# A change to a kernel

A Trainium2 kernel in Tile for eight cores. Each change is traced through the code before it is run; then its result is given, and at the end why.

## The reference

~~~python
import numpy as np
import jax
import jax.numpy as jnp
def _softmax(x, axis=-1):
    return jax.nn.softmax(x, axis=axis)
def _gelu(x):
    return jax.nn.gelu(x, approximate=True)
def _silu(x):
    return jax.nn.silu(x)
def _sigmoid(x):
    return jax.nn.sigmoid(x)
def _layernorm(x, axis=-1, eps=1e-05):
    m = jnp.mean(x, axis=axis, keepdims=True)
    v = jnp.var(x, axis=axis, keepdims=True)
    return (x - m) / jnp.sqrt(v + eps)
def _scatter_add(tgt, idx, src, axis=0):
    return tgt.at[idx].add(src)
def _segment_sum(src, seg, n):
    return jax.ops.segment_sum(src, seg, n)
kernel_name = 'mk_sandwich_d1_jaxref_r4_15874d'
def setup_float32(seed: int=0):
    np.random.seed(seed)
    _w = jnp.asarray
    def _L0_attn_setup():
        import jax, jax.numpy as jnp
        import numpy as np
        import math
        D_MODEL = 1024
        NUM_HEADS = 32
        NUM_KV_HEADS = 8
        HEAD_DIM = D_MODEL // NUM_HEADS
        GROUP = NUM_HEADS // NUM_KV_HEADS
        SEQ_LEN = 512
        BATCH = 2
        ROPE_THETA = 10000.0
        def apply_rope(x, start_pos=0):
            b, h, s, hd = x.shape
            inv_freq = 1.0 / ROPE_THETA ** (jnp.arange(0, hd, 2, dtype=jnp.float32) / hd)
            pos = jnp.arange(start_pos, start_pos + s, dtype=jnp.float32)
            ang = pos[:, None] * inv_freq[None, :]
            cos = jnp.cos(ang).astype(x.dtype)
            sin = jnp.sin(ang).astype(x.dtype)
            xr = x[..., 0::2]
            xi = x[..., 1::2]
            out_r = xr * cos - xi * sin
            out_i = xr * sin + xi * cos
            return jnp.stack([out_r, out_i], axis=-1).reshape(b, h, s, hd)
        key = jax.random.key(0)
        ks = jax.random.split(key, 5)
        qkv_dim = HEAD_DIM * (NUM_HEADS + 2 * NUM_KV_HEADS)
        scale = 1.0 / math.sqrt(D_MODEL)
        return {'x': jax.random.normal(ks[0], (BATCH, SEQ_LEN, D_MODEL), jnp.float32), 'w_qkv': jax.random.normal(ks[1], (qkv_dim, D_MODEL), jnp.float32) * scale, 'b_qkv': jax.random.normal(ks[2], (qkv_dim,), jnp.float32) * 0.01, 'w_o': jax.random.normal(ks[3], (D_MODEL, D_MODEL), jnp.float32) * scale, 'b_o': jax.random.normal(ks[4], (D_MODEL,), jnp.float32) * 0.01}
    _L0_attn_in = _L0_attn_setup()
    def _L0_ffn_setup():
        import jax, jax.numpy as jnp
        import numpy as np
        B, S, D_IN, D_OUT = (2, 512, 1024, 1024)
        E, K, R = (8, 2, 16)
        SCALING = 32.0 / 16.0
        key = jax.random.key(0)
        ks = jax.random.split(key, 6)
        x = jax.random.normal(ks[0], (B, S, D_IN), dtype=jnp.float32)
        gate_w = jax.random.normal(ks[1], (E, D_IN), dtype=jnp.float32) * 0.02
        base_w = jax.random.normal(ks[2], (D_OUT, D_IN), dtype=jnp.float32) * 0.02
        base_b = jax.random.normal(ks[3], (D_OUT,), dtype=jnp.float32) * 0.02
        lora_A = jax.random.normal(ks[4], (E, R, D_IN), dtype=jnp.float32) * 0.02
        lora_B = jax.random.normal(ks[5], (E, D_OUT, R), dtype=jnp.float32) * 0.02
        return {'x': x, 'gate_w': gate_w, 'base_w': base_w, 'base_b': base_b, 'lora_A': lora_A, 'lora_B': lora_B}
    _L0_ffn_in = _L0_ffn_setup()
    _d = {'L0_attn_x': _L0_attn_in['x'], 'L0_attn_w_qkv': _L0_attn_in['w_qkv'], 'L0_attn_b_qkv': _L0_attn_in['b_qkv'], 'L0_attn_w_o': _L0_attn_in['w_o'], 'L0_attn_b_o': _L0_attn_in['b_o'], 'L0_ffn_gate_w': _L0_ffn_in['gate_w'], 'L0_ffn_base_w': _L0_ffn_in['base_w'], 'L0_ffn_base_b': _L0_ffn_in['base_b'], 'L0_ffn_lora_A': _L0_ffn_in['lora_A'], 'L0_ffn_lora_B': _L0_ffn_in['lora_B']}
    _x0 = _d['L0_attn_x']
    _d['L0_attn_x'] = jax.random.normal(jax.random.fold_in(jax.random.key(0), 1), (4, 512, 1024), dtype=_x0.dtype)
    del _x0
    return _d
def reference_float32(L0_attn_x, L0_attn_w_qkv, L0_attn_b_qkv, L0_attn_w_o, L0_attn_b_o, L0_ffn_gate_w, L0_ffn_base_w, L0_ffn_base_b, L0_ffn_lora_A, L0_ffn_lora_B):
    def _L0_attn_ref(x, w_qkv, b_qkv, w_o, b_o):
        import jax, jax.numpy as jnp
        import numpy as np
        import math
        D_MODEL = 1024
        NUM_HEADS = 32
        NUM_KV_HEADS = 8
        HEAD_DIM = D_MODEL // NUM_HEADS
        GROUP = NUM_HEADS // NUM_KV_HEADS
        SEQ_LEN = 512
        BATCH = 2
        ROPE_THETA = 10000.0
        def apply_rope(x, start_pos=0):
            b, h, s, hd = x.shape
            inv_freq = 1.0 / ROPE_THETA ** (jnp.arange(0, hd, 2, dtype=jnp.float32) / hd)
            pos = jnp.arange(start_pos, start_pos + s, dtype=jnp.float32)
            ang = pos[:, None] * inv_freq[None, :]
            cos = jnp.cos(ang).astype(x.dtype)
            sin = jnp.sin(ang).astype(x.dtype)
            xr = x[..., 0::2]
            xi = x[..., 1::2]
            out_r = xr * cos - xi * sin
            out_i = xr * sin + xi * cos
            return jnp.stack([out_r, out_i], axis=-1).reshape(b, h, s, hd)
        bs, seq_len, d_model = x.shape
        qkv = x @ w_qkv.T + b_qkv
        q_dim = NUM_HEADS * HEAD_DIM
        kv_dim = NUM_KV_HEADS * HEAD_DIM
        q, k, v = jnp.split(qkv, [q_dim, q_dim + kv_dim], axis=-1)
        q = q.reshape(bs, seq_len, NUM_HEADS, HEAD_DIM).transpose(0, 2, 1, 3)
        k = k.reshape(bs, seq_len, NUM_KV_HEADS, HEAD_DIM).transpose(0, 2, 1, 3)
        v = v.reshape(bs, seq_len, NUM_KV_HEADS, HEAD_DIM).transpose(0, 2, 1, 3)
        q = apply_rope(q, 0)
        k = apply_rope(k, 0)
        k = jnp.repeat(k, GROUP, axis=1)
        v = jnp.repeat(v, GROUP, axis=1)
        scores = jnp.einsum('bhqd,bhkd->bhqk', q, k) / math.sqrt(HEAD_DIM)
        causal = jnp.tril(jnp.ones((seq_len, seq_len), dtype=bool))
        scores = jnp.where(causal[None, None, :, :], scores, jnp.float32(-1e+20))
        attn = jax.nn.softmax(scores, axis=-1)
        out = jnp.einsum('bhqk,bhkd->bhqd', attn, v)
        out = out.transpose(0, 2, 1, 3).reshape(bs, seq_len, d_model)
        return out @ w_o.T + b_o
    def _L0_ffn_ref(x, gate_w, base_w, base_b, lora_A, lora_B):
        import jax, jax.numpy as jnp
        import numpy as np
        B, S, D_IN, D_OUT = (2, 512, 1024, 1024)
        E, K, R = (8, 2, 16)
        SCALING = 32.0 / 16.0
        gate_logits = jnp.einsum('bsd,ed->bse', x, gate_w)
        weights, selected = jax.lax.top_k(gate_logits, K)
        weights = jax.nn.softmax(weights.astype(jnp.float32), axis=2).astype(x.dtype)
        result = jnp.einsum('bsd,od->bso', x, base_w) + base_b
        w_full = jnp.sum(jax.nn.one_hot(selected, E, dtype=x.dtype) * weights[..., None], axis=2)
        low = jnp.einsum('bsd,erd->ebsr', x, lora_A)
        lora_out = jnp.einsum('ebsr,eor,bse->bso', low, lora_B, w_full)
        result = result + SCALING * lora_out
        return result
    x = L0_attn_x
    x = x + _layernorm(_L0_attn_ref(_layernorm(x, axis=-1), L0_attn_w_qkv, L0_attn_b_qkv, L0_attn_w_o, L0_attn_b_o), axis=-1)
    x = x + _layernorm(_L0_ffn_ref(_layernorm(x, axis=-1), L0_ffn_gate_w, L0_ffn_base_w, L0_ffn_base_b, L0_ffn_lora_A, L0_ffn_lora_B), axis=-1)
    return x
_drawn_inputs = setup_float32
def setup_float32(seed=0):
    import zlib
    import numpy as np
    out = dict(_drawn_inputs(seed))
    spreads = {}
    factors = {'L0_ffn_base_b': 3.351}
    for name, (base, spread) in spreads.items():
        noise = np.random.default_rng([zlib.crc32(name.encode()), seed]).standard_normal(out[name].shape)
        drawn = base * np.exp(spread * noise) if base else spread * noise
        out[name] = jnp.asarray(drawn.astype(out[name].dtype))
    for name, factor in factors.items():
        out[name] = (out[name] * factor).astype(out[name].dtype)
    return out
def setup_inputs():
    return {k: jnp.asarray(v).astype(jnp.bfloat16) for k, v in setup_float32(0).items()}
def reference(**inputs):
    out = reference_float32(**{k: v.astype(jnp.float32) for k, v in inputs.items()})
    return jax.tree.map(lambda v: v.astype(jnp.bfloat16), out)
~~~

## The kernel

This version passes the check below.

~~~python
import math
from contextlib import ExitStack
import ml_dtypes
import numpy as np
import concourse.bass as bass
import concourse.tile as tile
from concourse import mybir
from concourse.kernels.custom_comms.operand import DstId, remote_transfer
from concourse.libnrt import (
    PhysicalAddress,
    get_dma_mask_from_physical,
    logical_to_physical_core_id,
)
BF = mybir.dt.bfloat16
F32 = mybir.dt.float32
ACT = mybir.ActivationFunctionType
ALU = mybir.AluOpType
AX = mybir.AxisListType
GROUPS = [list(range(8))]
EPS = 1e-5
def input_shard_spec():
    return {
        "L0_attn_x": (("core_a", "core_b"), None, None),
        "L0_attn_w_o": (("core_a", "core_b", "hbm"), None),
        "L0_ffn_base_w": (("core_a", "core_b", "hbm"), None),
        "L0_ffn_lora_A": (("core_a", "core_b", "hbm"), None, None),
        "L0_ffn_lora_B": (None, ("core_a", "core_b", "hbm"), None),
    }
def _consts():
    p = np.arange(128)
    t = np.arange(512)
    inv = 1.0 / 10000.0 ** (np.arange(0, 32, 2, dtype=np.float32) / 32)
    ang = t[None, :].astype(np.float32) * inv[(p % 32) // 2][:, None]
    cos = np.cos(ang)
    sin = np.sin(ang) * np.where(p % 2 == 0, -1.0, 1.0)[:, None]
    perm = np.zeros((128, 128), np.float32)
    perm[p ^ 1, p] = 1.0
    ident = np.eye(128, dtype=np.float32)
    keep = np.where(p[None, :] >= p[:, None], 3e38, 0.0)
    mask = np.zeros((128, 512), np.float32)
    mask[:, 384:] = np.where(p[None, :] > p[:, None], -1e30, 0.0)
    negsel = np.zeros((128, 128), np.float32)
    negsel[p % 32 == 0, :] = -1.0
    blk = (p[:, None] // 32 == np.arange(4)[None, :]).astype(np.float32)
    ones = np.ones((128, 128), np.float32)
    first = np.concatenate([ident, perm, ones], 1)
    second = np.concatenate([cos, sin, keep, keep, blk, negsel, mask], 1)
    return np.concatenate([first, second], 1).astype(ml_dtypes.bfloat16)
C_ID, C_PERM, C_ONE, C_COS, C_SIN, C_KEEP, C_BLK, C_SEL, C_MASK, C_END = np.cumsum(
    [0, 128, 128, 128, 512, 512, 256, 4, 128, 512]
).tolist()
SAFE = 29.0
def kernel(tc, ins, outs):
    nc = tc.nc
    out = outs[0]
    x = ins["L0_attn_x"]
    w_qkv, b_qkv = ins["L0_attn_w_qkv"], ins["L0_attn_b_qkv"]
    w_o, b_o = ins["L0_attn_w_o"], ins["L0_attn_b_o"]
    gate_w = ins["L0_ffn_gate_w"]
    base_w, base_b = ins["L0_ffn_base_w"], ins["L0_ffn_base_b"]
    lora_A, lora_B = ins["L0_ffn_lora_A"], ins["L0_ffn_lora_B"]
    scale = 1.0 / math.sqrt(32.0)
    of = out.rearrange("b s d -> (b s) d")
    ctab = nc.inline_tensor(_consts(), name="ctab")
    hs_sp = nc.sync.partition_id() % 2
    hs_act = nc.scalar.partition_id() % 2
    with (
        tc.sbuf_pool(name="sb", bufs=1) as sb,
        tc.psum_pool(name="ps", bufs=2) as ps,
        nc.allow_low_precision("bf16 intermediates"),
        nc.allow_non_contiguous_dma("small weights"),
        ExitStack() as es,
        ExitStack() as early,
    ):
        ea = early.enter_context(tc.sbuf_pool(name="ea", bufs=1))
        wk = early.enter_context(tc.sbuf_pool(name="wk", bufs=2))
        nc.scalar.preload_act_table_set("natural_log_exp_and_others")
        xs = ea.tile([128, 4, 1024], BF, name="xs")
        ct = sb.tile([128, C_END], BF, name="ct")
        wq = ea.tile([128, 6, 1024], BF, name="wq")
        wor = ea.tile([128, 1024], BF, name="wor")
        wbs = ea.tile([128, 1024], BF, name="wbs")
        las = ea.tile([16, 1024], BF, name="las")
        lbs = ea.tile([128, 8, 16], BF, name="lbs")
        gws = ea.tile([8, 1024], BF, name="gws")
        brq = ea.tile([1, 768], BF, name="brq")
        brow = ea.tile([1, 512], BF, name="brow")
        borow = sb.tile([1, 2, 1024], BF, name="borow")
        xo = sb.tile([128, 2, 1024], BF, name="xo")
        def load_x(t):
            nc.sync.dma_start(out=xs[:, t, :], in_=x[0, t * 128 : (t + 1) * 128, :])
        nc.scalar.dma_start(out=ct[:, 0:C_COS], in_=ctab[:, 0:C_COS])
        for t in range(4):
            load_x(t)
        for i in range(2):
            nc.scalar.dma_start(
                out=wq[:, 4 + i, :],
                in_=w_qkv[bass.ds(hs_act * 128 + 1024 + 256 * i, 128), :],
            )
        def load_q(g):
            rows = w_qkv[bass.ds(hs_sp * 512, 512), :]
            nc.sync.dma_start(
                out=wq[:, g, :],
                in_=rows.rearrange("(j g d) i -> g j d i", j=4, g=4)[g],
            )
        load_q(0)
        nc.scalar.dma_start(out=ct[:, C_COS:], in_=ctab[:, C_COS:])
        nc.scalar.dma_start(
            out=brq[:, 0:512], in_=b_qkv[bass.ds(hs_act * 512, 512)].unsqueeze(0)
        )
        for i in range(2):
            nc.scalar.dma_start(
                out=brq[:, 512 + 128 * i : 640 + 128 * i],
                in_=b_qkv[bass.ds(hs_act * 128 + 1024 + 256 * i, 128)].unsqueeze(0),
            )
        for g in range(1, 4):
            load_q(g)
        nc.sync.dma_start(out=wor[:], in_=w_o[:, :])
        nc.sync.dma_start(out=wbs[:], in_=base_w[:, :])
        nc.sync.dma_start(out=las[:], in_=lora_A[0, :, :])
        nc.sync.dma_start(out=gws[:], in_=gate_w[:, :])
        nc.sync.dma_start(out=lbs[:], in_=lora_B[:, :, :].rearrange("e o r -> o e r"))
        nc.sync.dma_start(out=borow[:, 0, :], in_=b_o[:].unsqueeze(0))
        nc.sync.dma_start(out=borow[:, 1, :], in_=base_b[:].unsqueeze(0))
        for t in range(2):
            nc.sync.dma_start(
                out=xo[:, t, :], in_=x[0, bass.ds(hs_sp * 256 + t * 128, 128), :]
            )
        ident = ct[:, C_ID : C_ID + 128]
        one128 = ct[0:1, C_ONE : C_ONE + 128]
        expo = sb.tile([128, 2], F32, name="expo")
        nc.gpsimd.memset(expo[:, 0:1], -0.5)
        nc.gpsimd.memset(expo[:, 1:2], -1.0)
        mT = ea.tile([128, 4, 512], BF, name="mT")
        nc.gpsimd.memset(mT[:], 0.0)
        mpad = ea.tile([128, 4, 128], BF, name="mpad")
        nc.gpsimd.memset(mpad[:], 0.0)
        iota = sb.tile([128, 8], F32, name="iota")
        nc.gpsimd.iota(
            iota[:], pattern=[[1, 8]], base=0, channel_multiplier=0,
            allow_small_or_imprecise_dtypes=True,
        )
        nc.gpsimd.tensor_copy(
            out=brow[:].rearrange("p (g j d) -> p g j d", j=4, g=4),
            in_=brq[:, 0:512].rearrange("p (j g d) -> p g j d", j=4, g=4),
        )
        wos = ea.tile([128, 2, 4, 128], BF, name="wos")
        for a in range(2):
            nc.gpsimd.tensor_copy(
                out=wos[:, a, :, :].rearrange("p g (j d) -> p g j d", j=4),
                in_=wor[:, a * 512 : (a + 1) * 512].rearrange(
                    "p (j g d) -> p g j d", j=4, g=4
                ),
            )
        pack_o = ea.tile([128, 1024], BF, name="pack_o")
        pack_f = ea.tile([128, 1280], BF, name="pack_f")
        ag_o = sb.tile([128, 8, 1024], BF, name="ag_o")
        ag_f = sb.tile([128, 8, 1280], BF, name="ag_f")
        xa = [sb.tile([128, 2, 256], BF, name=f"xa{g}") for g in range(4)]
        gath = [sb.tile([128, 7, 1024], BF, name=f"gath{t}") for t in range(2)]
        cc = es.enter_context(
            tc.collective(
                replica_groups=GROUPS,
                shared_outs=[ag_o[:], ag_f[:]]
                + [a[:] for a in xa]
                + [a[:] for a in gath],
                sems=8,
            )
        )
        s_ago, s_agf = cc.sems[0:2]
        s_xa, s_out = cc.sems[2:6], cc.sems[6:8]
        def mm(o, l, r, start=True, stop=True):
            nc.tensor.matmul(o, l, r, start=start, stop=stop, skip_group_check=True)
        def ln_stats(halves, name):
            st = wk.tile([128, 2, 6], F32, name="st_" + name)
            for i, h in enumerate(halves):
                nc.vector.bn_stats(out=st[:, i, :], in_=h)
            mv = wk.tile([128, 2], F32, name="mv_" + name)
            nc.vector.bn_aggr(out=mv[:], in_=st[:].rearrange("p a b -> p (a b)"))
            rs = wk.tile([128, 2], F32, name="rs_" + name)
            nc.gpsimd.tensor_scalar_add(rs[:, 0:1], mv[:, 1:2], EPS)
            nc.gpsimd.tensor_tensor(
                out=rs[:, 1:2], in0=rs[:, 0:1], in1=expo[:, 0:1], op=ALU.pow
            )
            return mv[:, 0:1], rs[:, 1:2]
        xT = ea.tile([128, 8, 512], BF, name="xT")
        for t in range(4):
            mean, rstd = ln_stats([xs[:, t, 0:512], xs[:, t, 512:1024]], "ln1")
            xl = wk.tile([128, 1024], BF, name="xl")
            nc.vector.tensor_scalar(
                out=xl[:], in0=xs[:, t, :], scalar1=mean, scalar2=rstd,
                op0=ALU.subtract, op1=ALU.mult,
            )
            pt = ps.tile([128, 8, 128], BF, name="pt", tag="t")
            for kt in range(8):
                nc.tensor.transpose(
                    pt[:, kt, :], xl[:, kt * 128 : (kt + 1) * 128], ident
                )
            if t % 2:
                nc.scalar.copy(out=xT[:, :, t * 128 : (t + 1) * 128], in_=pt[:])
            else:
                nc.vector.tensor_copy(out=xT[:, :, t * 128 : (t + 1) * 128], in_=pt[:])
        wqT = [ea.tile([128, 8, 128], BF, name=f"wqT{i}") for i in range(6)]
        def turn(src, dst, eng):
            pt = ps.tile([128, 8, 128], BF, name="pt", tag="t")
            for kt in range(8):
                nc.tensor.transpose(pt[:, kt, :], src(kt), ident)
            if eng == "act":
                nc.scalar.copy(out=dst, in_=pt[:])
            else:
                nc.vector.tensor_copy(out=dst, in_=pt[:])
        def turn_q(i, eng):
            turn(lambda kt: wq[:, i, kt * 128 : (kt + 1) * 128], wqT[i][:], eng)
        for i in (4, 0, 5):
            turn_q(i, "act")
        pb = ps.tile([128, 5], F32, name="pb", tag="o")
        one1 = ct[0:1, C_ONE : C_ONE + 1]
        for g in range(4):
            mm(pb[:, g : g + 1], brow[:, g * 128 : (g + 1) * 128], one1)
        mm(pb[:, 4:5], brq[:, 512:640], one1)
        bcol = sb.tile([128, 5], F32, name="bcol")
        nc.vector.tensor_copy(out=bcol[:], in_=pb[:])
        qk = [ea.tile([128, 512], BF, name=f"qk{g}") for g in range(5)]
        sq = [ea.tile([128, 512], BF, name=f"sq{g}") for g in range(5)]
        cosT, sinT = ct[:, C_COS : C_COS + 512], ct[:, C_SIN : C_SIN + 512]
        def project(g, eng):
            pq = ps.tile([128, 512], F32, name="pq", tag="t")
            for kt in range(8):
                mm(pq[:], wqT[g][:, kt, :], xT[:, kt, :], kt == 0, kt == 7)
            qb = wk.tile([128, 512], BF, name="qb")
            if eng == "act":
                nc.scalar.activation(
                    out=qb[:], in_=pq[:], func=ACT.Identity, bias=bcol[:, g : g + 1]
                )
            else:
                nc.vector.tensor_scalar(
                    out=qb[:], in0=pq[:], scalar1=bcol[:, g : g + 1], scalar2=None,
                    op0=ALU.add,
                )
            pr = ps.tile([128, 512], F32, name="pr", tag="t")
            mm(pr[:], ct[:, C_PERM : C_PERM + 128], qb[:])
            nc.gpsimd.tensor_mul(out=sq[g][:], in0=qb[:], in1=qb[:])
            t1 = wk.tile([128, 512], BF, name="t1")
            nc.vector.tensor_mul(out=t1[:], in0=qb[:], in1=cosT)
            t2 = wk.tile([128, 512], BF, name="t2")
            nc.vector.tensor_mul(out=t2[:], in0=pr[:], in1=sinT)
            nc.vector.tensor_add(out=qk[g][:], in0=t1[:], in1=t2[:])
        project(4, "act")
        project(0, "act")
        vs = ea.tile([128, 4, 128], BF, name="vs")
        pv = ps.tile([128, 4, 128], F32, name="pv", tag="o")
        for t in range(4):
            mm(pv[:, t, :], one128, brq[:, 640:768], True, False)
            for kt in range(8):
                mm(
                    pv[:, t, :], xT[:, kt, t * 128 : (t + 1) * 128], wqT[5][:, kt, :],
                    False, kt == 7,
                )
        nc.vector.tensor_copy(out=vs[:], in_=pv[:])
        kT = qk[4]
        aT = [ea.tile([128, 2, 256], BF, name=f"aT{g}") for g in range(4)]
        def row_max(g):
            m32 = wk.tile([128, 4, 4], F32, name="m32")
            for qt in range(4):
                w = (qt + 1) * 128
                for j in range(4):
                    js = slice(32 * j, 32 * j + 32)
                    s = ps.tile([128, 512], F32, name="s", tag="t")
                    mm(s[:, 0:w], qk[g][js, qt * 128 : w], kT[js, 0:w])
                    junk = wk.tile([128, 512], BF, name="junk")
                    nc.vector.tensor_tensor_reduce(
                        out=junk[:, 0:w], in0=s[:, 0:w],
                        in1=ct[:, C_MASK + 512 - w : C_MASK + 512],
                        scale=1.0, scalar=-3e38, op0=ALU.add, op1=ALU.max,
                        accum_out=m32[:, qt, j : j + 1],
                    )
            nc.gpsimd.tensor_copy(
                out=mpad[:].rearrange("p q (j r) -> p q j r", j=4)[:, :, :, 0],
                in_=m32[:],
            )
            pm = ps.tile([128, 512], BF, name="pm", tag="t")
            for qt in range(4):
                nc.tensor.transpose(
                    pm[:, qt * 128 : (qt + 1) * 128], mpad[:, qt, :], ident
                )
            nc.vector.tensor_copy(out=mT[:, g, :], in_=pm[:])
        def attend(g, use_max):
            po = ps.tile([128, 512], F32, name="po", tag="o")
            pz = ps.tile([128, 512], F32, name="pz", tag="o")
            for kt in range(4):
                q0 = kt * 128
                w = 512 - q0
                for jp in range(2):
                    st = ps.tile([128, 2, 512], F32, name="st", tag="big")
                    for jj in range(2):
                        j = jp * 2 + jj
                        js = slice(32 * j, 32 * j + 32)
                        mm(
                            st[:, jj, 0:w], kT[js, q0 : q0 + 128], qk[g][js, q0:512],
                            True, not use_max,
                        )
                        if use_max:
                            mm(
                                st[:, jj, 0:w], ct[js, C_SEL : C_SEL + 128],
                                mT[js, g, q0:512], False, True,
                            )
                    pT = wk.tile([128, 2, 512], BF, name="pT", bufs=6)
                    nc.scalar.activation(
                        out=pT[:, :, 0:w], in_=st[:, :, 0:w], func=ACT.Exp, scale=scale
                    )
                    nc.vector.tensor_tensor(
                        out=pT[:, :, 0:128], in0=pT[:, :, 0:128],
                        in1=ct[:, C_KEEP : C_KEEP + 256].rearrange(
                            "p (a b) -> p a b", a=2
                        ),
                        op=ALU.min,
                    )
                    for jj in range(2):
                        j = jp * 2 + jj
                        js = slice(32 * j, 32 * j + 32)
                        mm(po[js, q0:512], vs[:, kt, js], pT[:, jj, 0:w], kt == 0, kt == 3)
                        mm(
                            pz[js, q0:512], ct[:, C_ONE : C_ONE + 32], pT[:, jj, 0:w],
                            kt == 0, kt == 3,
                        )
            zs = wk.tile([128, 512], F32, name="zs", bufs=1)
            nc.vector.tensor_copy(out=zs[:], in_=pz[:])
            rz = wk.tile([128, 512], F32, name="rz", bufs=1)
            nc.gpsimd.tensor_tensor(
                out=rz[:], in0=zs[:], in1=expo[:, 1:2].to_broadcast([128, 512]),
                op=ALU.pow,
            )
            nc.vector.tensor_mul(
                out=aT[g][:].rearrange("p h t -> p (h t)"), in0=po[:], in1=rz[:]
            )
        turn(
            lambda i: wos[:, i // 4, i % 4, :],
            pack_o[:].rearrange("p (a b) -> p a b", a=8), "dve",
        )
        cc.remote_dma_broadcast_einops(
            ag_o[:], pack_o[:], remote_sem=s_ago, repeat="R p f -> S p R f"
        )
        turn(
            lambda kt: wbs[:, kt * 128 : (kt + 1) * 128],
            pack_f[:, 0:1024].rearrange("p (a b) -> p a b", a=8), "dve",
        )
        pt = ps.tile([128, 8, 128], BF, name="pt", tag="t")
        for kt in range(8):
            nc.tensor.transpose(
                pt[:, 0, kt * 16 : (kt + 1) * 16],
                las[:, kt * 128 : (kt + 1) * 128], ident[0:16, 0:16],
            )
            nc.tensor.transpose(
                pt[:, 2, kt * 8 : (kt + 1) * 8],
                gws[:, kt * 128 : (kt + 1) * 128], ident[0:8, 0:8],
            )
        nc.tensor.transpose(pt[:, 1, :], lbs[:].rearrange("p e r -> p (e r)"), ident)
        nc.vector.tensor_copy(
            out=pack_f[:, 1024:1280], in_=pt[:, 0:2, :].rearrange("p a b -> p (a b)")
        )
        gT = sb.tile([128, 8, 8], BF, name="gT")
        nc.vector.tensor_copy(
            out=gT[:].rearrange("p a b -> p (a b)"), in_=pt[:, 2, 0:64]
        )
        cc.remote_dma_broadcast_einops(
            ag_f[:], pack_f[:], remote_sem=s_agf, repeat="R p f -> S p R f"
        )
        cc.wait_inc(s_ago, 16, acquire=[ag_o[:]])
        cc.wait_inc(s_agf, 16, acquire=[ag_f[:]])
        attend(0, False)
        for g in range(1, 4):
            turn_q(g, "dve")
            project(g, "dve")
        pn = ps.tile([128, 5, 4, 4], F32, name="pn", tag="t")
        for g in range(5):
            for t in range(4):
                mm(
                    pn[:, g, t, :], sq[g][:, t * 128 : (t + 1) * 128],
                    ct[:, C_BLK : C_BLK + 4],
                )
        n2 = sb.tile([128, 2], BF, name="n2")
        nc.vector.tensor_reduce(
            out=n2[:, 0:1], in_=pn[:, 0:4, :, :].rearrange("p a b c -> p (a b c)"),
            axis=AX.X, op=ALU.max,
        )
        nc.vector.tensor_reduce(
            out=n2[:, 1:2], in_=pn[:, 4, :, :].rearrange("p b c -> p (b c)"),
            axis=AX.X, op=ALU.max,
        )
        pn2 = ps.tile([1, 2, 128], BF, name="pn2", tag="t")
        for i in range(2):
            nc.tensor.transpose(pn2[:, i, :], n2[:, i : i + 1], ident)
        nm = sb.tile([1, 2], F32, name="nm")
        nc.vector.tensor_reduce(out=nm[:], in_=pn2[:], axis=AX.X, op=ALU.max)
        bound = sb.tile([1, 1], F32, name="bound")
        nc.vector.tensor_mul(out=bound[:], in0=nm[:, 0:1], in1=nm[:, 1:2])
        flag = sb.tile([1, 1], mybir.dt.int32, name="flag")
        nc.vector.tensor_scalar(
            out=flag[:], in0=bound[:], scalar1=(SAFE / scale) ** 2, scalar2=None,
            op0=ALU.is_gt,
        )
        unsafe = nc.values_load(flag[:], min_val=0, max_val=1)
        with tc.If(unsafe > 0):
            for g in range(4):
                row_max(g)
            attend(0, True)
        def exchange(g):
            for arm in tc.SwitchCoreId([mybir.EngineType.Pool], n=128):
                rank = arm.logical % 8
                base = arm.logical - rank
                taken, transfers = 0, []
                for half in range(2):
                    dst = logical_to_physical_core_id(
                        base + (rank & ~1) + half, arm.node_id_4, trn_type="TRN2"
                    )
                    free = get_dma_mask_from_physical(arm.pa.phys, dst) & ~taken
                    mine = [e for e in range(16) if free >> e & 1][:8]
                    mask = sum(1 << e for e in mine)
                    taken |= mask
                    pa = PhysicalAddress.from_phys(dst)
                    transfers.append(
                        remote_transfer(
                            dst_ids=[DstId(rid=pa.rid, pnc=pa.pnc)],
                            dma_engine_mask=mask,
                            remote_sem=s_xa[g].sem,
                            src=aT[g][:, half, :],
                            dst=xa[g][:, rank & 1, :],
                        )
                    )
                cc.remote_dma_fused(transfers)
            cc.wait_inc(s_xa[g], 16, acquire=[xa[g][:]])
        def halves(tag):
            if tag == "t":
                return [ps.tile([128, 512], F32, name=f"ph{n}", tag="t")[:] for n in range(2)]
            b = ps.tile([128, 2, 512], F32, name="pbig", tag="big")
            return [b[:, n, :] for n in range(2)]
        def wo_bias(py):
            for n in range(2):
                mm(py[n], one128, borow[:, 0, n * 512 : (n + 1) * 512], True, False)
        def wo_part(py, t, g):
            for n in range(2):
                for a in range(2):
                    kt = a * 4 + g
                    mm(
                        py[n].rearrange("p (r o) -> p r o", r=4),
                        xa[g][:, a, t * 128 : (t + 1) * 128],
                        ag_o[:, 4 * n : 4 * n + 4, kt * 128 : (kt + 1) * 128],
                        False, g == 3 and a == 1,
                    )
        def post(py, t):
            mean1, rstd1 = ln_stats(py, "lny")
            x1 = wk.tile([128, 1024], F32, name="x1")
            for n in range(2):
                ns = slice(n * 512, (n + 1) * 512)
                nc.vector.scalar_tensor_tensor(
                    out=x1[:, ns], in0=py[n], scalar=rstd1, in1=xo[:, t, ns],
                    op0=ALU.mult, op1=ALU.add,
                )
            sh = wk.tile([128, 3], F32, name="sh")
            nc.gpsimd.tensor_mul(out=sh[:, 0:1], in0=mean1, in1=rstd1)
            mean, rstd = ln_stats([x1[:, 0:512], x1[:, 512:1024]], "ln2")
            xl2 = wk.tile([128, 1024], BF, name="xl2")
            nc.vector.tensor_scalar(
                out=xl2[:], in0=x1[:], scalar1=mean, scalar2=rstd,
                op0=ALU.subtract, op1=ALU.mult,
            )
            pt = ps.tile([128, 8, 128], BF, name="pt", tag="o")
            for kt in range(8):
                nc.tensor.transpose(
                    pt[:, kt, :], xl2[:, kt * 128 : (kt + 1) * 128], ident
                )
            x2T = wk.tile([128, 8, 128], BF, name="x2T")
            nc.scalar.copy(out=x2T[:], in_=pt[:])
            pl = ps.tile([128, 136], F32, name="pl", tag="o")
            for kt in range(8):
                mm(pl[:, 128:136], x2T[:, kt, :], gT[:, kt, :], kt == 0, kt == 7)
            for kt in range(8):
                mm(
                    pl[:, 0:128].rearrange("p (e r) -> p e r", e=8), x2T[:, kt, :],
                    ag_f[:, :, 1024 + kt * 16 : 1024 + kt * 16 + 16], kt == 0, kt == 7,
                )
            lg = wk.tile([128, 8], F32, name="lg")
            nc.vector.tensor_copy(out=lg[:], in_=pl[:, 128:136])
            mx = wk.tile([128, 8], F32, name="mx")
            nc.vector.max(out=mx[:], in_=lg[:])
            ix = wk.tile([128, 8], mybir.dt.uint32, name="ix")
            nc.vector.max_index(out=ix[:], in_max=mx[:], in_values=lg[:])
            ixf = wk.tile([128, 2], F32, name="ixf")
            nc.vector.tensor_copy(out=ixf[:], in_=ix[:, 0:2])
            gsc = wk.tile([128, 4], F32, name="gsc")
            nc.vector.tensor_sub(out=gsc[:, 0:1], in0=mx[:, 1:2], in1=mx[:, 0:1])
            nc.scalar.activation(out=gsc[:, 1:2], in_=gsc[:, 0:1], func=ACT.Exp)
            nc.vector.tensor_scalar(
                out=gsc[:, 2:3], in0=gsc[:, 1:2], scalar1=0.5, scalar2=0.5,
                op0=ALU.mult, op1=ALU.add,
            )
            w12 = wk.tile([128, 2], F32, name="w12")
            nc.vector.reciprocal(out=w12[:, 0:1], in_=gsc[:, 2:3])
            nc.vector.tensor_mul(out=w12[:, 1:2], in0=w12[:, 0:1], in1=gsc[:, 1:2])
            wf = wk.tile([128, 2, 8], F32, name="wf")
            for i in range(2):
                nc.vector.tensor_scalar(
                    out=wf[:, i, :], in0=iota[:], scalar1=ixf[:, i : i + 1],
                    scalar2=w12[:, i : i + 1], op0=ALU.is_equal, op1=ALU.mult,
                )
            wf2 = wk.tile([128, 8], F32, name="wf2")
            nc.vector.tensor_add(out=wf2[:], in0=wf[:, 0, :], in1=wf[:, 1, :])
            hs = wk.tile([128, 8, 16], BF, name="hs")
            nc.vector.tensor_mul(
                out=hs[:], in0=pl[:, 0:128].rearrange("p (e r) -> p e r", e=8),
                in1=wf2[:].unsqueeze(2).to_broadcast([128, 8, 16]),
            )
            pf = halves("big")
            for n in range(2):
                ns = slice(n * 512, (n + 1) * 512)
                rs = slice(4 * n, 4 * n + 4)
                o3 = pf[n].rearrange("p (r o) -> p r o", r=4)
                mm(pf[n], one128, borow[:, 1, ns], True, False)
                for kt in range(8):
                    mm(o3, x2T[:, kt, :], ag_f[:, rs, kt * 128 : (kt + 1) * 128], False, False)
            ph = ps.tile([128, 128], BF, name="ph", tag="o")
            nc.tensor.transpose(ph[:], hs[:].rearrange("p e r -> p (e r)"), ident)
            hT = wk.tile([128, 128], BF, name="hT")
            nc.scalar.copy(out=hT[:], in_=ph[:])
            for n in range(2):
                mm(
                    pf[n].rearrange("p (r o) -> p r o", r=4), hT[:],
                    ag_f[:, 4 * n : 4 * n + 4, 1152:1280], False, True,
                )
            mean2, rstd2 = ln_stats(pf, "lnf")
            nc.gpsimd.tensor_mul(out=sh[:, 1:2], in0=mean2, in1=rstd2)
            nc.gpsimd.tensor_scalar(
                out=sh[:, 2:3], in0=sh[:, 1:2], scalar1=sh[:, 0:1], scalar2=-1.0,
                op0=ALU.add, op1=ALU.mult,
            )
            ob = wk.tile([128, 1024], BF, name="ob")
            on = wk.tile([128, 1024], F32, name="on")
            for n in range(2):
                ns = slice(n * 512, (n + 1) * 512)
                nc.vector.scalar_tensor_tensor(
                    out=on[:, ns], in0=pf[n], scalar=rstd2, in1=x1[:, ns],
                    op0=ALU.mult, op1=ALU.add,
                )
                nc.scalar.activation(
                    out=ob[:, ns], in_=on[:, ns], func=ACT.Identity, bias=sh[:, 2:3]
                )
            for arm in tc.SwitchCoreId(
                [mybir.EngineType.Pool, mybir.EngineType.SP], n=128
            ):
                rank = arm.logical % 8
                if rank:
                    dst = logical_to_physical_core_id(
                        arm.logical - rank, arm.node_id_4, trn_type="TRN2"
                    )
                    pa = PhysicalAddress.from_phys(dst)
                    cc.remote_dma_fused(
                        [
                            remote_transfer(
                                dst_ids=[DstId(rid=pa.rid, pnc=pa.pnc)],
                                dma_engine_mask=get_dma_mask_from_physical(
                                    arm.pa.phys, dst
                                ),
                                remote_sem=s_out[t].sem,
                                src=ob[:],
                                dst=gath[t][:, rank - 1, :],
                            )
                        ]
                    )
                else:
                    senders = (
                        logical_to_physical_core_id(
                            arm.logical + r, arm.node_id_4, trn_type="TRN2"
                        )
                        for r in range(1, 8)
                    )
                    cc.wait_inc(
                        s_out[t],
                        sum(
                            bin(get_dma_mask_from_physical(p, arm.pa.phys)).count("1")
                            for p in senders
                        ),
                        acquire=[gath[t][:]],
                    )
                    nc.sync.dma_start(out=of[t * 128 : (t + 1) * 128, :], in_=ob[:])
                    nc.sync.dma_start(
                        out=of[256:, :].rearrange("(r t p) d -> t p r d", r=7, t=2)[t],
                        in_=gath[t][:],
                    )
        exchange(0)
        py0 = halves("t")
        wo_bias(py0)
        for g in range(1, 4):
            attend(g, True)
            exchange(g)
            wo_part(py0, 0, g - 1)
        wo_part(py0, 0, 3)
        py1 = halves("big")
        wo_bias(py1)
        for g in range(4):
            wo_part(py1, 1, g)
        early.close()
        wk = late = es.enter_context(
            tc.sbuf_pool(name="late", bufs=2, reuse_waits="tile")
        )
        post(py0, 0)
        post(py1, 1)
~~~

## The check

Each version is built for the chip and then run in the instruction-level simulator with its race detector on. The run must end, and the outputs must be finite and agree with the reference within bounds. A version can fail by a data race, a semaphore race, a deadlock, NaN or inf, wrong values, a read of memory that it has not written, or a refusal by the build. The simulator fills memory that was never written with NaN and refuses most reads of bytes that still belong to an earlier tile. Tile gives a tile its slot at its first write; tiles of one tag take their slots in the order in which the code first writes them, while other ready work may be reordered; a deadlock over slots is found when the kernel is built.

## Change 1, to the kernel above

~~~diff
--- before.py
+++ after.py
@@ -49,7 +49,7 @@
 C_ID, C_PERM, C_ONE, C_COS, C_SIN, C_KEEP, C_BLK, C_SEL, C_MASK, C_END = np.cumsum(
     [0, 128, 128, 128, 512, 512, 256, 4, 128, 512]
 ).tolist()
-SAFE = 29.0
+SAFE = 63.0
 def kernel(tc, ins, outs):
     nc = tc.nc
     out = outs[0]
@@ -213,7 +213,7 @@
             turn(lambda kt: wq[:, i, kt * 128 : (kt + 1) * 128], wqT[i][:], eng)
         for i in (4, 0, 5):
             turn_q(i, "act")
-        pb = ps.tile([128, 5], F32, name="pb", tag="o")
+        pb = ps.tile([128, 5], F32, name="pb", tag="t")
         one1 = ct[0:1, C_ONE : C_ONE + 1]
         for g in range(4):
             mm(pb[:, g : g + 1], brow[:, g * 128 : (g + 1) * 128], one1)
@@ -247,8 +247,9 @@
             nc.vector.tensor_add(out=qk[g][:], in0=t1[:], in1=t2[:])
         project(4, "act")
         project(0, "act")
-        vs = ea.tile([128, 4, 128], BF, name="vs")
-        pv = ps.tile([128, 4, 128], F32, name="pv", tag="o")
+        vs = ea.tile([128, 4, 4, 33], BF, name="vs")
+        nc.gpsimd.memset(vs[:, :, :, 32], 1.0)
+        pv = ps.tile([128, 4, 128], F32, name="pv", tag="t")
         for t in range(4):
             mm(pv[:, t, :], one128, brq[:, 640:768], True, False)
             for kt in range(8):
@@ -256,7 +257,9 @@
                     pv[:, t, :], xT[:, kt, t * 128 : (t + 1) * 128], wqT[5][:, kt, :],
                     False, kt == 7,
                 )
-        nc.vector.tensor_copy(out=vs[:], in_=pv[:])
+        nc.vector.tensor_copy(
+            out=vs[:, :, :, 0:32], in_=pv[:].rearrange("p t (j d) -> p t j d", j=4)
+        )
         kT = qk[4]
         aT = [ea.tile([128, 2, 256], BF, name=f"aT{g}") for g in range(4)]
         def row_max(g):
@@ -285,8 +288,8 @@
                 )
             nc.vector.tensor_copy(out=mT[:, g, :], in_=pm[:])
         def attend(g, use_max):
-            po = ps.tile([128, 512], F32, name="po", tag="o")
-            pz = ps.tile([128, 512], F32, name="pz", tag="o")
+            po = ps.tile([128, 2, 512], F32, name="po", tag="o", bufs=1)
+            po = po[:, :, 0:264].rearrange("p h (t j e) -> p h t j e", t=2, j=4)
             for kt in range(4):
                 q0 = kt * 128
                 w = 512 - q0
@@ -317,21 +320,29 @@
                     )
                     for jj in range(2):
                         j = jp * 2 + jj
-                        js = slice(32 * j, 32 * j + 32)
-                        mm(po[js, q0:512], vs[:, kt, js], pT[:, jj, 0:w], kt == 0, kt == 3)
-                        mm(
-                            pz[js, q0:512], ct[:, C_ONE : C_ONE + 32], pT[:, jj, 0:w],
-                            kt == 0, kt == 3,
-                        )
-            zs = wk.tile([128, 512], F32, name="zs", bufs=1)
-            nc.vector.tensor_copy(out=zs[:], in_=pz[:])
-            rz = wk.tile([128, 512], F32, name="rz", bufs=1)
-            nc.gpsimd.tensor_tensor(
-                out=rz[:], in0=zs[:], in1=expo[:, 1:2].to_broadcast([128, 512]),
-                op=ALU.pow,
-            )
-            nc.vector.tensor_mul(
-                out=aT[g][:].rearrange("p h t -> p (h t)"), in0=po[:], in1=rz[:]
+                        for qt in range(kt, 4):
+                            mm(
+                                po[:, qt // 2, qt % 2, j, 0:33],
+                                pT[:, jj, (qt - kt) * 128 : (qt - kt + 1) * 128],
+                                vs[:, kt, j, :], kt == 0, kt == qt,
+                            )
+            rz = wk.tile([128, 4, 4], F32, name="rz")
+            am = wk.tile([128, 4, 4, 32], BF, name="am")
+            pa = ps.tile([128, 4, 128], BF, name="pa", tag="t")
+            for h in range(2):
+                hs = slice(2 * h, 2 * h + 2)
+                nc.vector.reciprocal(out=rz[:, hs, :], in_=po[:, h, :, :, 32])
+                nc.vector.tensor_mul(
+                    out=am[:, hs, :, :], in0=po[:, h, :, :, 0:32],
+                    in1=rz[:, hs, :].unsqueeze(3).to_broadcast([128, 2, 4, 32]),
+                )
+            for qt in range(4):
+                nc.tensor.transpose(
+                    pa[:, qt, :], am[:, qt, :, :].rearrange("p j d -> p (j d)"), ident
+                )
+            nc.vector.tensor_copy(
+                out=aT[g][:].rearrange("p h t -> p (h t)"),
+                in_=pa[:].rearrange("p a b -> p (a b)"),
             )
         turn(
             lambda i: wos[:, i // 4, i % 4, :],
@@ -430,9 +441,9 @@
                 cc.remote_dma_fused(transfers)
             cc.wait_inc(s_xa[g], 16, acquire=[xa[g][:]])
         def halves(tag):
-            if tag == "t":
-                return [ps.tile([128, 512], F32, name=f"ph{n}", tag="t")[:] for n in range(2)]
-            b = ps.tile([128, 2, 512], F32, name="pbig", tag="big")
+            b = ps.tile(
+                [128, 2, 512], F32, name="pbig", tag=tag, bufs=1 if tag == "o" else 2
+            )
             return [b[:, n, :] for n in range(2)]
         def wo_bias(py):
             for n in range(2):
@@ -464,14 +475,14 @@
                 out=xl2[:], in0=x1[:], scalar1=mean, scalar2=rstd,
                 op0=ALU.subtract, op1=ALU.mult,
             )
-            pt = ps.tile([128, 8, 128], BF, name="pt", tag="o")
+            pt = ps.tile([128, 8, 128], BF, name="pt", tag="t")
             for kt in range(8):
                 nc.tensor.transpose(
                     pt[:, kt, :], xl2[:, kt * 128 : (kt + 1) * 128], ident
                 )
             x2T = wk.tile([128, 8, 128], BF, name="x2T")
             nc.scalar.copy(out=x2T[:], in_=pt[:])
-            pl = ps.tile([128, 136], F32, name="pl", tag="o")
+            pl = ps.tile([128, 136], F32, name="pl", tag="t")
             for kt in range(8):
                 mm(pl[:, 128:136], x2T[:, kt, :], gT[:, kt, :], kt == 0, kt == 7)
             for kt in range(8):
@@ -518,7 +529,7 @@
                 mm(pf[n], one128, borow[:, 1, ns], True, False)
                 for kt in range(8):
                     mm(o3, x2T[:, kt, :], ag_f[:, rs, kt * 128 : (kt + 1) * 128], False, False)
-            ph = ps.tile([128, 128], BF, name="ph", tag="o")
+            ph = ps.tile([128, 128], BF, name="ph", tag="t")
             nc.tensor.transpose(ph[:], hs[:].rearrange("p e r -> p (e r)"), ident)
             hT = wk.tile([128, 128], BF, name="hT")
             nc.scalar.copy(out=hT[:], in_=ph[:])
@@ -587,14 +598,14 @@
                         in_=gath[t][:],
                     )
         exchange(0)
-        py0 = halves("t")
-        wo_bias(py0)
         for g in range(1, 4):
             attend(g, True)
             exchange(g)
-            wo_part(py0, 0, g - 1)
-        wo_part(py0, 0, 3)
-        py1 = halves("big")
+        py0 = halves("big")
+        wo_bias(py0)
+        for g in range(4):
+            wo_part(py0, 0, g)
+        py1 = halves("o")
         wo_bias(py1)
         for g in range(4):
             wo_part(py1, 1, g)
~~~

### Trace

1. Hunks in order.
 - `SAFE` goes from 29.0 to 63.0; it feeds the `flag` threshold.
 - `pb` and `pv` move from PSUM tag `o` to `t`.
 - `vs` becomes [128,4,4,33], with a GpSimd memset of column 32 and a copy of `pv` into columns 0:32.
 - `attend` drops `pz`, `zs` and the pow. `po` becomes [128,2,512] F32 in tag `o`, `bufs=1`, viewed as (h, t, j, e) with e=33. The matmuls now take `pT` as stationary and `vs` as moving.
 - The tail of `attend` adds `rz`, `am`, `pa` (tag `t`), reciprocals, multiplies, four transposes and a copy into `aT[g]`.
 - `halves` allocates only two-bank tiles, in `big` or in `o` with `bufs=1`.
 - `pt`, `pl` and `ph` in `post` move to `t`.
 - `py0` now comes from `big` after all attends and exchanges; `py1` comes from `o`.

2. PSUM space. Tag `t` takes two slots of one bank, 2 banks. Its largest members are 2048 bytes (`pq`, `pv`, and `pt` at 8*128*2). Tag `big` takes two slots of 4096 bytes, 4 banks. Tag `o` takes one slot of 4096 bytes, 2 banks. The sum is 8, the whole of PSUM. No tile of tag `o` with the default two buffers remains: `pb`, `pv`, `pt`, `pl` and `ph` all say `tag="t"`, and both remaining users pass `bufs=1`. It fits.

3. SBUF. `vs` grows from 1024 to 1056 bytes per partition. `zs` and `rz` at 2048 bytes each go away; the new `rz` (64 bytes) and `am` (1024 bytes) have two buffers each, 2176 bytes before padding. The total falls.

4. Is any slot wait circular? In `attend`, `po` holds the one `o` slot until the reciprocal and multiply of h=1 have read it. `pa` is first written by a transpose that needs the h=0 part of `am`, so it comes after `po`'s last matmul of h=0. The next attend's `po` waits only for those VectorE reads, which wait for nothing later. In `post(py0, 0)`, `py0` holds one `big` slot and `pf` takes the other; `py1` holds `o`. Tag `t` sees `pt`, `pl`, `ph`: `pt` ends with the `x2T` copy, so `ph` has a slot while `pl` still lives. `post(py1, 1)` then needs a `big` slot for `pf`, and `py0` has been read by then. No cycle appears.

5. Is `vs` fully written before its reads? Column 32 of every (t, j) is set by `nc.gpsimd.memset(vs[:, :, :, 32], 1.0)`, an SBUF write, which GpSimd may do. Columns 0:32 come from the `pv` copy. The read `vs[:, kt, j, :]` starts at a multiple of 66 bytes, aligned for bf16. All 33 columns have writers.

6. Indices of the new matmul. At kt=0, `pT[:, jj, (qt - kt) * 128 : ...]` for qt=0..3 covers columns 0..511. At kt=1, w=384 and qt=1..3 covers 0..383. At kt=3, qt=3 covers 0..127, the diagonal block that the `C_KEEP` min has masked. Contraction is over 128 keys, output is 128 queries by 33 columns. One h block is 264*4 = 1056 bytes, inside one bank. Shapes and bounds hold.

7. Does accumulation across kt survive? The flag is start `kt == 0`. The cells of one bank are two qt values times four j, all on 128 partitions, hence on all four quadrants. The Trainium skill's PSUM page says a `first_mm` matmul clears the written bits of its whole 2 KiB bank on the quadrants it writes, and that a later matmul without it overwrites wherever the bit is clear.

 Bank 0 (h=0), trip kt=0, starts in issue order: (j0,qt0), (j0,qt1), (j1,qt0), (j1,qt1), ..., (j3,qt0), (j3,qt1). Every one has start=True and clears the bits of the others; the data stays. After the last, only the 33 columns of (j3,qt1) have bits set.

 Bank 1: the last start is (j3,qt3), so only its columns have bits set.

 The open groups are interleaved: (j0,qt1) opens at kt=0 and is not closed until kt=1, with later starts between.

8. Trip kt=1, start=False, qt=1..3. (j0,qt1): bit clear, so the product overwrites the kt=0 sum and sets the bit. (j1,qt1) and (j2,qt1) likewise. (j3,qt1) has its bit set and adds. In bank 1, (j0..j2,qt2), (j3,qt2) and (j0..j2,qt3) are overwritten; only (j3,qt3) adds. So 10 of the 12 cells with qt≥1 lose keys 0..127. Trips kt=2 and kt=3 find the bits set and add normally. Row tile qt=0 finishes at kt=0 and is right, since clearing touches bits, not data.

9. Could something stop it earlier? `mm` passes `skip_group_check=True`, so the printed code asks for the group check to be skipped. The matmuls into one bank of `po` keep their program order on TensorE, so the loss does not depend on the schedule. The matmuls are ordered, so this is no race.

10. Are the values finite? The ones column is lost together with the values, so the denominator still sums the keys kept. At (j0,qt1), the kt=1 diagonal block includes each query's own key, which gives a positive sum, so the reciprocal is finite. With `SAFE` 63, an exponential reaches at most about e^63 = 2e27, far below the F32 limit; at the low end e^-63 is about 4e-28, still normal. No NaN or inf arises.

11. Size of the error. For queries 128..255 in three of every four heads, attention covers only the diagonal block instead of up to 256 keys; queries 256..511 lose 128 keys in most heads. The result goes through `w_o` and then a layernorm, which rescales it to unit spread, so the discrepancy in the residual is of order one over 384 of 512 rows.

12. Remaining places. The reciprocal reads one PSUM tensor; the multiply has one PSUM input (`po`) and one SBUF input (`rz`), legal for VectorE. The `pa` transposes write bf16 in contiguous runs of 128. `pv` groups each finish before the next start in their bank, and so do the two groups of `pl`; those are sound. In `halves("big")` and `halves("o")` each half is a separate bank, with one start each from the bias matmul. `exchange` still waits on `s_xa[g]` before any `wo_part`.

13. Weighing: space, slots, initialisation and operand legality close. The interleaved starts of step 7 lose partial sums on every schedule and in every attend call, with finite results. The forecast is finite output that misses the reference by a wide margin.

Verdict before the run: it gives wrong values (chance of passing: 3 in 100).

### Result

The version gave wrong values.

~~~text
AssertionError: relative error 4.532315e-01 > 2e-2
assert 0.4532315270524236 < 0.02
~~~

## Trying a fix

Steps 7 and 8 found this fault: the interleaved `kt == 0` starts in `po` leave only (j3,qt1) and (j3,qt3) marked, which explains relative error 4.532315e-01 against 2e-2. A repair needs one clearing start per bank, ordered before every product in it, whatever the schedule.

~~~diff
--- before.py
+++ after.py
@@ -290,4 +290,9 @@
         def attend(g, use_max):
             po = ps.tile([128, 2, 512], F32, name="po", tag="o", bufs=1)
+            for h in range(2):
+                mm(
+                    po[:, h, 0:264], one128, ct[0:1, C_MASK : C_MASK + 264],
+                    True, False,
+                )
             po = po[:, :, 0:264].rearrange("p h (t j e) -> p h t j e", t=2, j=4)
             for kt in range(4):
@@ -325,5 +330,5 @@
                                 po[:, qt // 2, qt % 2, j, 0:33],
                                 pT[:, jj, (qt - kt) * 128 : (qt - kt + 1) * 128],
-                                vs[:, kt, j, :], kt == 0, kt == qt,
+                                vs[:, kt, j, :], False, kt == qt,
                             )
             rz = wk.tile([128, 4, 4], F32, name="rz")
~~~

Each bank is opened once by a matmul that writes zeros, from the first 264 of the mask's 384 zero columns, over every cell. It overlaps all later products, so each follows it and adds. The new operand is loaded and [1, 264] fits one bank; no slot or byte is added. What remains is a second fault hidden by the wrong values, such as the new tail's bf16 rounding, and that looks small. Chance of passing: 90 in 100.

The patched version passed the check.

The run confirms that the opener and `False` close the fault; they were not run apart, and the patched version was not run on a chip. The patch cures it and keeps the whole change, at two added matmuls per `attend`. "A repair needs one clearing start per bank" is too strong: on trn2 a VectorE memset to 0.0 with no start at all also serves. The printed code shows no other place to mend.

## Why change 1 failed

The deciding rule is on the Trainium skill's PSUM page: `first_mm` clears the written bits of the whole 2 KiB bank on the quadrants it writes, and a later matmul without it overwrites where the bit is clear. In the original kernel `po[js, q0:512]` and `pz[js, q0:512]` gave each j its own quadrant, so no start could clear another group. A chip would give wrong values too: the page reports the lost sums as measured on trn2, with no error raised.

The trace in hindsight. The forecast before the first run was right. Steps 7 and 8 decided it, and their count of ten in twelve holds: nine cells for j0 to j2 with qt 1 to 3, plus (j3,qt2).

Step 12 is false in "`exchange` still waits on `s_xa[g]`": `cc.wait_inc` only declares the coming count, and the reads of `xa[g]` in `wo_part` wait through `acquire=`; its conclusion on order holds.

The passing run of the patched version settles PSUM space, slot cycles, the initialisation of `vs` and operand legality as far as the build and the simulator check them. The trace named no second fault, and none showed.

To carry over. When a change moves accumulation groups from separate quadrants into columns of one PSUM bank, list the starts in issue order per bank and quadrant. A start loses sums when another group there has already begun and still has a product to add; groups that run one after another may each start.
